# A change to a kernel

A Trainium2 kernel in Tile for eight cores. Each change is traced through the code before it is run; then its result is given, and at the end why.

## The inputs

From the reference program:

~~~python
kernel_name = 'mk_recurrent_d1_jaxref_r4_9e49bf'
~~~

The reference program's inputs, by name, type and shape, before any split over the cores:

~~~text
L0_attn_hidden_states: bfloat16 [4, 512, 512]
L0_attn_slope_rate: bfloat16 [16, 1, 1]
L0_attn_w_qkv: bfloat16 [6144, 512]
L0_attn_w_gate: bfloat16 [2048, 512]
L0_attn_w_out: bfloat16 [512, 2048]
L0_attn_norm_w: bfloat16 [2048]
L0_ffn_router_weight: bfloat16 [64, 512]
L0_ffn_router_bias: bfloat16 [64]
L0_ffn_expert_bias: bfloat16 [64, 512]
~~~

## The kernel

This version passes the check below.

~~~python
import concourse.bass as bass
import concourse.tile as tile
from concourse import mybir
from concourse.libnrt import (
    PhysicalAddress,
    get_dma_mask_from_physical,
    logical_to_physical_core_id,
)
from concourse.masks import make_identity
BF = mybir.dt.bfloat16
F32 = mybir.dt.float32
ACT = mybir.ActivationFunctionType
ALU = mybir.AluOpType
AX = mybir.AxisListType
POOL = mybir.EngineType.Pool
NH = 8
NT = 4
LN_EPS = 1e-5
RMS_EPS = 1e-6
def input_shard_spec():
    return {
        "L0_attn_hidden_states": (("core_a", "core_b"), None, None),
        "L0_attn_slope_rate": ("hbm", None, None),
        "L0_attn_w_qkv": ("hbm", None),
        "L0_attn_w_gate": ("hbm", None),
                "L0_attn_norm_w": ("hbm",),
            }
def _target(arm, rank):
    lg = arm.logical
    phys = logical_to_physical_core_id(
        lg - lg % 8 + rank, arm.node_id_4, trn_type="TRN2"
    )
    pa = PhysicalAddress.from_phys(phys)
    return pa, get_dma_mask_from_physical(arm.pa.phys, phys)
def kernel(tc, ins, outs):
    nc = tc.nc
    x = ins["L0_attn_hidden_states"]
    slope = ins["L0_attn_slope_rate"]
    wqkv = ins["L0_attn_w_qkv"]
    wgate = ins["L0_attn_w_gate"]
    wout = ins["L0_attn_w_out"]
    normw = ins["L0_attn_norm_w"]
    rw = ins["L0_ffn_router_weight"]
    rb = ins["L0_ffn_router_bias"]
    eb = ins["L0_ffn_expert_bias"]
    out = outs[0]
    with (
        tc.sbuf_pool(name="const", bufs=1) as cp,
        tc.sbuf_pool(name="work", bufs=2) as wp,
        tc.psum_pool(name="ps", bufs=1) as pp,
        tc.manual_schedule(),
    ):
        _body(tc, cp, wp, pp, x, slope, wqkv, wgate, wout, normw, rw, rb, eb, out)
def _body(tc, cp, wp, pp, x, slope, wqkv, wgate, wout, normw, rw, rb, eb, out):
    nc = tc.nc
    xt = cp.tile([128, NT, 512], BF, name="xt")
    slf = cp.tile([128, 8], F32, name="slf")
    nc.gpsimd.dma_start(
        out=slf[:], in_=slope.rearrange("h a b -> (a b) h").to_broadcast([128, 8])
    )
    for t in range(NT):
        eng = (nc.sync, nc.scalar)[t % 2]
        eng.dma_start(out=xt[:, t, :], in_=x[0, t * 128 : (t + 1) * 128, :])
    wq = cp.tile([128, NH, 4, 384], BF, name="wq")
    wg = cp.tile([128, 4, 1024], BF, name="wg")
    wo = cp.tile([128, 2 * NH, 512], BF, name="wo")
    rwt = cp.tile([128, 4, 64], BF, name="rwt")
    rwl = cp.tile([96, 512], BF, name="rwl")
    rbt = cp.tile([128, 64], BF, name="rbt")
    ebt = cp.tile([128, 512], BF, name="ebt")
    def load_head(h):
        nc.sync.dma_start(
            out=wq[:, h, :, :], in_=wqkv[h * 384 : (h + 1) * 384, :], transpose=True
        )
    def load_g(a, b):
        nc.sync.dma_start(
            out=wg[:, :, a * 128 : b * 128],
            in_=wgate[a * 128 : b * 128, :],
            transpose=True,
        )
    for h in range(2):
        nc.sync.dma_start(
            out=wq[:, h, :, 256:384],
            in_=wqkv[h * 384 + 256 : h * 384 + 384, :],
            transpose=True,
        )
    def load_qk(h):
        nc.sync.dma_start(
            out=wq[:, h, :, 0:256],
            in_=wqkv[h * 384 : h * 384 + 256, :],
            transpose=True,
        )
    load_qk(0)
    load_g(0, 2)
    load_qk(1)
    load_head(2)
    wo_src = []
    def load_wo(part):
        if part == 0:
            hb = nc.sync.partition_id() & 1
            for a in (hb * 1024, 1024 - hb * 1024):
                for b in (0, 512):
                    wo_src.append(nc.sync.snap(a + b))
        nc.sync.dma_start(
            out=wo[:, part * 4 : part * 4 + 4, :],
            in_=wout[:, bass.ds(wo_src[part], 512)],
            transpose=True,
        )
    def load_after(h):
        if h == 0:
            load_g(2, 4)
            load_head(3)
        if h == 1:
            load_head(4)
            load_g(4, 8)
        if h == 2:
            load_head(5)
            load_head(6)
        if h == 3:
            load_head(7)
        for part in {3: (0,), 4: (1, 2), 5: (3,)}.get(h, ()):
            load_wo(part)
    warm = cp.tile([128, 512], BF, name="warm")
    nc.vector.memset(warm[:], 0.0)
    ident = cp.tile([128, 128], BF, name="ident")
    make_identity(nc, ident[:])
    ones_col = cp.tile([128, 1], BF, name="ones_col")
    nc.vector.memset(ones_col[:], 1.0)
    wb = cp.tile([128, 2, 64], BF, name="wb")
    mhalf = cp.tile([128, 4], F32, name="mhalf")
    nc.vector.memset(mhalf[:], -0.5)
    epst = cp.tile([128, 1], F32, name="epst")
    nc.vector.memset(epst[:], LN_EPS)
    epsr = cp.tile([128, 1], F32, name="epsr")
    nc.vector.memset(epsr[:], 0.5 * RMS_EPS)
    dist = cp.tile([128, 256], F32, name="dist")
    nc.gpsimd.iota(
        dist[:, 0:128],
        pattern=[[-1, 128]],
        base=0,
        channel_multiplier=1,
        allow_small_or_imprecise_dtypes=True,
    )
    nc.gpsimd.iota(
        dist[:, 128:256],
        pattern=[[-1, 128]],
        base=-1,
        channel_multiplier=0,
        allow_small_or_imprecise_dtypes=True,
    )
    kdd = cp.tile([128, 1], F32, name="kdd")
    nc.vector.tensor_copy(kdd[:], dist[:, 127:128])
    nc.vector.tensor_scalar_min(dist[:, 0:128], dist[:, 0:128], 0.0)
    nc.scalar.preload_act_table_set("natural_log_exp_and_others")
    nc.gpsimd.dma_start(out=rwl[0:64, :], in_=rw[:, :])
    nc.gpsimd.dma_start(
        out=rwl[64:72, 0:128], in_=normw.rearrange("(h e) -> h e", e=128)
    )
    ps_warm = pp.tile([128, 512], F32, name="ps_warm", tag="sc", bufs=3)
    for i in range(9):
        if i == 5:
            pid_pe = nc.tensor.snap(nc.tensor.partition_id() & 1)
            own_pe = nc.tensor.snap(pid_pe * 256)
        nc.tensor.matmul(
            ps_warm[:], lhsT=warm[:, 0:128], rhs=warm[:], start=True, stop=True
        )
    st = cp.tile([128, NT, 6], F32, name="st")
    mv = cp.tile([128, NT, 2], F32, name="mv")
    rstd = cp.tile([128, NT], F32, name="rstd")
    ve = cp.tile([128, NT], F32, name="ve")
    xn = cp.tile([128, NT, 512], BF, name="xn")
    xnt = cp.tile([128, 4, 512], BF, name="xnt")
    mk = cp.tile([128, NH, 256], BF, name="mk")
    l128 = cp.tile([128, 8], F32, name="l128")
    kdec = cp.tile([128, 8], F32, name="kdec")
    nwh = cp.tile([128, 8], F32, name="nwh")
    def stats(t):
        nc.vector.bn_stats(out=st[:, t, :], in_=xt[:, t, :])
    def aggr(t):
        nc.vector.bn_aggr(out=mv[:, t, :], in_=st[:, t, :])
    def root_pool(t):
        nc.vector.tensor_scalar(
            ve[:, t : t + 1], mv[:, t, 1:2], LN_EPS, None, op0=ALU.add
        )
        nc.gpsimd.tensor_tensor(
            out=rstd[:, t : t + 1],
            in0=ve[:, t : t + 1],
            in1=mhalf[:, 0:1],
            op=ALU.pow,
        )
    def root_act(lo, hi, var, scale):
        nc.scalar.activation(
            ve[:, lo:hi], var, ACT.Ln, bias=epst[:], scale=scale
        )
        nc.scalar.activation(rstd[:, lo:hi], ve[:, lo:hi], ACT.Exp, scale=-0.5)
    nm1 = cp.tile([128, 1], F32, name="nm1")
    vs1 = cp.tile([128, 1], F32, name="vs1")
    junk = cp.tile([128, 512], BF, name="junk")
    def stats_act():
        nc.scalar.activation(
            junk[:], xt[:, 1, :], ACT.Copy, scale=-1.0 / 512, accum_out=nm1[:]
        )
        nc.scalar.activation(
            junk[:], xt[:, 1, :], ACT.Square, bias=nm1[:], accum_out=vs1[:]
        )
    def apply(t):
        nc.vector.tensor_scalar(
            xn[:, t, :],
            xt[:, t, :],
            nm1[:] if t == 1 else mv[:, t, 0:1],
            rstd[:, t : t + 1],
            op0=ALU.add if t == 1 else ALU.subtract,
            op1=ALU.mult,
        )
    def trans(t):
        ps_x = pp.tile([128, 4, 128], BF, name="ps_x", tag="proj", bufs=3)
        for k in range(4):
            nc.tensor.transpose(
                ps_x[:, k, :], xn[:, t, k * 128 : (k + 1) * 128], ident[:]
            )
        return ps_x
    def evac(t, ps_x):
        if t > 1:
            nc.vector.tensor_copy(xnt[:, :, t * 128 : (t + 1) * 128], ps_x[:])
        else:
            nc.scalar.copy(xnt[:, :, t * 128 : (t + 1) * 128], ps_x[:])
    dsl = cp.tile([128, NH, 256], F32, name="dsl")
    def mk_scale(lo, hi):
        for h in range(lo, hi):
            nc.gpsimd.tensor_scalar(
                dsl[:, h, :], dist[:], slf[:, h : h + 1], 0.0, op0=ALU.mult, op1=ALU.add
            )
    def mk_exp(lo, hi):
        nc.scalar.activation(mk[:, lo:hi, :], dsl[:, lo:hi, :], ACT.Exp)
    def mk_fix(lo, hi):
        nc.gpsimd.affine_select(
            out=mk[:, lo:hi, 0:128],
            in_=mk[:, lo:hi, 0:128],
            pattern=[[0, hi - lo], [1, 128]],
            compare_op=ALU.is_ge,
            fill=0.0,
            base=0,
            channel_multiplier=-1,
        )
    vv = cp.tile([128, NT, NH, 128], BF, name="vv")
    qT = cp.tile([128, NH, 512], BF, name="qT")
    kT = cp.tile([128, NH, 512], BF, name="kT")
    gw = cp.tile([128, NH, 512], BF, name="gw")
    hT = cp.tile([128, 2, 6, 256], BF, name="hT")
    hL = cp.tile([128, 2, 2, 256], BF, name="hL")
    sq = cp.tile([128, NH, 512], BF, name="sq")
    def v_part(ps, p, u, i):
        t = 2 * u + i
        for k in range(4):
            nc.tensor.matmul(
                ps[:, i, :, :],
                lhsT=xnt[:, k, t * 128 : (t + 1) * 128],
                rhs=wq[:, 2 * p : 2 * p + 2, k, 256:384],
                start=(k == 0),
                stop=(k == 3),
            )
    def v_tile(tag="proj"):
        return pp.tile([128, 2, 2, 128], F32, name="ps_v", tag=tag, bufs=3)
    def v_head(h):
        ps = pp.tile([128, NT, 128], F32, name="ps_v", tag="proj", bufs=3)
        for t in range(NT):
            for k in range(4):
                nc.tensor.matmul(
                    ps[:, t, :],
                    lhsT=xnt[:, k, t * 128 : (t + 1) * 128],
                    rhs=wq[:, h, k, 256:384],
                    start=(k == 0),
                    stop=(k == 3),
                )
        nc.scalar.activation(vv[:, :, h, :], ps[:], ACT.Silu)
    def v_act(p, u, ps):
        nc.scalar.activation(
            vv[:, 2 * u : 2 * u + 2, 2 * p : 2 * p + 2, :], ps[:], ACT.Silu
        )
    def proj(w):
        ps = pp.tile([128, 512], F32, name="ps_p", tag="proj", bufs=3)
        for k in range(4):
            nc.tensor.matmul(
                ps[:], lhsT=w(k), rhs=xnt[:, k, :], start=(k == 0), stop=(k == 3)
            )
        return ps
    def proj_k(h):
        ps = proj(lambda k: wq[:, h, k, 128:256])
        nc.scalar.activation(kT[:, h, :], ps[:], ACT.Silu)
    def proj_q(h):
        ps = proj(lambda k: wq[:, h, k, 0:128])
        nc.scalar.activation(qT[:, h, :], ps[:], ACT.Silu)
    def qk(h):
        proj_k(h)
        proj_q(h)
    def gate_mm(h):
        ps = proj(lambda k: wg[:, k, h * 128 : (h + 1) * 128])
        tg = wp.tile([128, 512], F32, name="tg")
        nc.scalar.activation(tg[:], ps[:], ACT.Tanh, scale=0.5)
        return tg
    def gate_w(h, tg):
        nc.vector.tensor_scalar(
            gw[:, h, :], tg[:], 1.0, nwh[:, h : h + 1], op0=ALU.add, op1=ALU.mult
        )
    def gate(h):
        gate_w(h, gate_mm(h))
    stats_act()
    stats(0)
    aggr(0)
    root_pool(0)
    mk_scale(0, 4)
    root_act(1, 2, vs1[:], 1.0 / 512)
    stats(2)
    aggr(2)
    root_act(2, 3, mv[:, 2, 1:2], 1.0)
    apply(0)
    xs = [trans(0)]
    evac(0, xs[0])
    stats(3)
    aggr(3)
    root_act(3, 4, mv[:, 3, 1:2], 1.0)
    ps_r = pp.tile([128, 4, 72], BF, name="ps_r", tag="misc", bufs=2)
    for k in range(4):
        n = 72 if k == 0 else 64
        nc.tensor.transpose(
            ps_r[:, k, 0:n],
            rwl[0:n, k * 128 : (k + 1) * 128],
            ident[0:n, 0:n],
        )
    v0 = v_tile("sc")
    for t in range(1, NT):
        apply(t)
        xs.append(trans(t))
        if t == 1:
            v_part(v0, 0, 0, 0)
    for t in range(1, NT):
        evac(t, xs[t])
    v_part(v0, 0, 0, 1)
    v1 = v_tile("sc")
    v_part(v1, 0, 1, 0)
    v_part(v1, 0, 1, 1)
    mk_exp(0, 4)
    nc.scalar.activation(l128[:], slf[:], ACT.Exp, scale=-128.0)
    nc.scalar.activation(kdec[:], slf[:], ACT.Exp, scale=kdd[:])
    nc.vector.tensor_copy(rwt[:], ps_r[:, :, 0:64])
    nc.vector.tensor_scalar(nwh[:], ps_r[:, 0, 64:72], 0.5, None, op0=ALU.mult)
    pid_v = nc.vector.snap(nc.vector.partition_id() & 1)
    own_v = nc.vector.snap(pid_v * 2)
    mk_scale(4, 8)
    mk_exp(4, 8)
    nc.gpsimd.dma_start(
        out=rbt[:], in_=rb.rearrange("(a e) -> a e", a=1).to_broadcast([128, 64])
    )
    mk_fix(0, 4)
    mk_fix(4, 8)
    for t in range(2):
        nc.gpsimd.dma_start(out=ebt[t * 64 : t * 64 + 64, :], in_=eb[:, :])
    qk(0)
    ps_l = pp.tile([128, 2, 64], F32, name="ps_l", tag="misc", bufs=2)
    for t in range(2):
        for k in range(4):
            nc.tensor.matmul(
                ps_l[:, t, :],
                lhsT=xnt[:, k, bass.ds(own_pe + t * 128, 128)],
                rhs=rwt[:, k, :],
                start=(k == 0),
                stop=(k == 3),
            )
    mx = cp.tile([128, 2], F32, name="mx")
    lg = cp.tile([128, 2, 64], F32, name="lg")
    for t in range(2):
        nc.vector.tensor_add(lg[:, t, :], ps_l[:, t, :], rbt[:])
    nc.vector.reduce_max(mx[:], lg[:], axis=AX.X)
    nc.vector.tensor_scalar(mx[:], mx[:], -0.5, None, op0=ALU.mult)
    th = cp.tile([128, 2, 64], F32, name="th")
    den = cp.tile([128, 2, 64], F32, name="den")
    ex = cp.tile([128, 2, 64], F32, name="ex")
    se = cp.tile([128, 2], F32, name="se")
    rs = cp.tile([128, 2], F32, name="rs")
    sw = cp.tile([128, 2], F32, name="sw")
    m8 = cp.tile([128, 2, 8], F32, name="m8")
    rest = cp.tile([128, 2, 64], F32, name="rest")
    wbt = cp.tile([128, 128], BF, name="wbt")
    gg = cp.tile([128, 2, 512], BF, name="gg")
    def router_tanh():
        for t in range(2):
            nc.scalar.activation(
                th[:, t, :],
                lg[:, t, :],
                ACT.Tanh,
                bias=mx[:, t : t + 1],
                scale=0.5,
            )
        nc.gpsimd.tensor_scalar(
            den[:], th[:], -1.0, 1.0, op0=ALU.mult, op1=ALU.add
        )
        nc.gpsimd.tensor_scalar(th[:], th[:], 1.0, None, op0=ALU.add)
    def router_exp():
        nc.vector.reciprocal(den[:], den[:])
    def router_sum():
        nc.vector.tensor_mul(ex[:], th[:], den[:])
        nc.vector.reduce_sum(se[:], ex[:], axis=AX.X)
    def router_topk():
        for t in range(2):
            nc.vector.max(out=m8[:, t, :], in_=ex[:, t, :])
            nc.vector.match_replace(
                out=rest[:, t, :],
                in_to_replace=m8[:, t, :],
                in_values=ex[:, t, :],
                imm_value=0.0,
            )
    def router_weights():
        nc.vector.reciprocal(rs[:], se[:])
        nc.vector.reduce_sum(sw[:], m8[:], axis=AX.X)
        nc.vector.tensor_mul(sw[:], sw[:], rs[:])
        nc.vector.tensor_sub(rest[:], ex[:], rest[:])
        for t in range(2):
            nc.vector.tensor_scalar(
                wb[:, t, :], rest[:, t, :], rs[:, t : t + 1], None, op0=ALU.mult
            )
    def router_tr():
        ps_w = pp.tile([128, 128], BF, name="ps_w", tag="misc", bufs=2)
        nc.tensor.transpose(ps_w[:], wb[:].rearrange("p a e -> p (a e)"), ident[:])
        nc.vector.tensor_copy(wbt[:], ps_w[:])
    def router_mm():
        ps_f = [
            pp.tile([128, 512], F32, name="ps_f", tag="misc", bufs=2) for _ in range(2)
        ]
        for t in range(2):
            nc.tensor.matmul(
                ps_f[t][:],
                lhsT=wbt[t * 64 : t * 64 + 64, :],
                rhs=ebt[t * 64 : t * 64 + 64, :],
                start=True,
                stop=True,
            )
        return ps_f
    def router_out(t, ps_f):
        fp = wp.tile([128, 512], F32, name="fp")
        nc.vector.scalar_tensor_tensor(
            fp[:],
            xn[:, bass.ds(own_v + t, 1), :].rearrange("p a f -> p (a f)"),
            sw[:, t : t + 1],
            ps_f[t][:],
            op0=ALU.mult,
            op1=ALU.add,
        )
        return fp
    def router_silu(t, fp):
        nc.scalar.activation(gg[:, t, :], fp[:], ACT.Silu)
    def ktr(h):
        ps = pp.tile([128, 3, 128], BF, name="ps_k", tag="sc", bufs=3)
        for j in range(3):
            nc.tensor.transpose(
                ps[:, j, :], kT[:, h, j * 128 : (j + 1) * 128], ident[:]
            )
        kd = wp.tile([128, 3, 128], BF, name="kd")
        nc.scalar.activation(kd[:], ps[:], ACT.Copy, scale=kdec[:, h : h + 1])
        return kd
    def ktd(h):
        kr = wp.tile([128, 3, 128], BF, name="kr")
        nc.sync.dma_start(out=kr[:], in_=kT[:, h, 0:384], transpose=True)
        load_after(h)
        return kr
    def kd_scale(h, kr):
        kd = wp.tile([128, 3, 128], BF, name="kds")
        nc.vector.tensor_scalar(kd[:], kr[:], kdec[:, h : h + 1], None, op0=ALU.mult)
        return kd
    def scores(h):
        qd = wp.tile([128, 3, 128], BF, name="qd")
        nc.vector.tensor_tensor(
            out=qd[:],
            in0=qT[:, h, 128:512].rearrange("p (a f) -> p a f", a=3),
            in1=mk[:, h : h + 1, 128:256].to_broadcast([128, 3, 128]),
            op=ALU.mult,
        )
        ps = pp.tile([128, 4, 128], F32, name="ps_a", tag="sc", bufs=3)
        for j in range(4):
            nc.tensor.matmul(
                ps[:, j, :],
                lhsT=kT[:, h, j * 128 : (j + 1) * 128],
                rhs=qT[:, h, j * 128 : (j + 1) * 128],
                start=True,
                stop=True,
            )
        pt = wp.tile([128, 4, 128], BF, name="pt")
        nc.vector.tensor_tensor(
            out=pt[:],
            in0=ps[:],
            in1=mk[:, h : h + 1, 0:128].to_broadcast([128, 4, 128]),
            op=ALU.mult,
        )
        return pt, qd
    def states(h, kd):
        ps = pp.tile([128, 3, 128], F32, name="ps_kv", tag="sc", bufs=3)
        for j in range(3):
            nc.tensor.matmul(
                ps[:, j, :], lhsT=kd[:, j, :], rhs=vv[:, j, h, :], start=True, stop=True
            )
        kv = wp.tile([128, 3, 128], BF, name="kv")
        nc.vector.tensor_copy(kv[:, 0, :], ps[:, 0, :])
        for j in (1, 2):
            nc.vector.scalar_tensor_tensor(
                kv[:, j, :],
                kv[:, j - 1, :],
                l128[:, h : h + 1],
                ps[:, j, :],
                op0=ALU.mult,
                op1=ALU.add,
            )
        return kv
    def mix(dst, h, blocks):
        pt, qd = pts[h]
        for j in blocks:
            nc.tensor.matmul(
                dst(j),
                lhsT=vv[:, j, h, :],
                rhs=pt[:, j, :],
                start=(j == blocks[0]),
                stop=(j == 0),
                skip_group_check=True,
            )
        for j in blocks:
            if j > 0:
                nc.tensor.matmul(
                    dst(j),
                    lhsT=kvs[h][:, j - 1, :],
                    rhs=qd[:, j - 1, :],
                    start=False,
                    stop=True,
                    skip_group_check=True,
                )
    def av_mm(h):
        ps = pp.tile([128, 512], F32, name="ps_o", tag="proj", bufs=3)
        mix(lambda j: ps[:, j * 128 : (j + 1) * 128], h, range(4))
        return ps
    def gated(h, ps):
        nc.vector.tensor_tensor(
            out=hT[:, :, h, :],
            in0=ps[:].rearrange("p (a f) -> p a f", a=2),
            in1=gw[:, h, :].rearrange("p (a f) -> p a f", a=2),
            op=ALU.mult,
        )
    def squared(h, ps):
        nc.scalar.activation(sq[:, h, :], ps[:], ACT.Square)
    def av(h):
        ps = av_mm(h)
        gated(h, ps)
        squared(h, ps)
    sqa = cp.tile([128, 512], F32, name="sqa")
    sqb = cp.tile([128, 512], BF, name="sqb")
    def add_sq(h):
        nc.gpsimd.tensor_tensor(
            out=sqb[:] if h == 6 else sqa[:],
            in0=sq[:, 0, :] if h == 1 else sqa[:],
            in1=sq[:, h, :],
            op=ALU.add,
        )
    def sums(ps_ss, src, first):
        for t in range(NT):
            nc.tensor.matmul(
                ps_ss[:, t : t + 1],
                lhsT=src[:, t * 128 : (t + 1) * 128],
                rhs=ones_col[:],
                start=(first and t == 0),
                stop=not first,
                skip_group_check=True,
            )
    hx = cp.tile([128, NH, 256], BF, name="hx")
    ssr = cp.tile([128, NT], F32, name="ssr")
    ssb = cp.tile([128, NT], F32, name="ssb")
    PROJ = (
        (0, 0, 256),
        (0, 256, 512),
        (1, 0, 128),
        (1, 128, 256),
        (1, 256, 384),
        (1, 384, 448),
        (1, 448, 512),
    )
    PIECES = ((0, 0, 128), (0, 128, 256)) + PROJ[1:]
    STORES = ((0, 0, 256), (0, 256, 512), (1, 0, 256), (1, 256, 512))
    stores = [cp.tile([128, 8, 256], BF, name=f"gath{i}") for i in range(4)]
    gath = [
        stores[2 * t + f0 // 256][:, :, f0 % 256 : (f1 - 1) % 256 + 1]
        for t, f0, f1 in PIECES
    ]
    is0 = nc.sync.partition_id() == 0
    RG = [list(range(8))]
    pts = {}
    kvs = {}
    fps = {}
    krs = {0: ktd(0)}
    kds = {}
    for h in range(7):
        if h > 0:
            proj_k(h)
            krs[h] = ktd(h)
            if h > 1:
                kvs[h - 1] = states(h - 1, kds[h - 1])
            if h == 2:
                router_exp()
            proj_q(h)
            if h == 1:
                kds[0] = kd_scale(0, krs[0])
                kvs[0] = states(0, kds[0])
            else:
                av(h - 1)
        if h == 0:
            v_act(0, 0, v0)
            v_act(0, 1, v1)
        if h == 5:
            router_tr()
        g = h if h < 6 else 7
        tg = gate_mm(g)
        if h == 1:
            av(0)
        pts[h] = scores(h)
        gate_w(g, tg)
        if h > 0:
            kds[h] = kd_scale(h, krs[h])
        if h > 0:
            (None, list, router_sum, router_topk, router_weights, list, list)[h]()
        if h == 0:
            router_tanh()
        if h == 5:
            ps_f = router_mm()
            fps[0] = router_out(0, ps_f)
        if h == 6:
            router_silu(0, fps[0])
            fps[1] = router_out(1, ps_f)
        if h > 0:
            v_head(h + 1)
        if h > 1:
            add_sq(h - 1)
    router_silu(1, fps[1])
    probe = cp.tile([1, 8], BF, name="probe")
    nc.gpsimd.tensor_copy(probe[:], vv[0:1, 0, 7, 0:8])
    with tc.collective(
        replica_groups=RG,
        shared_outs=[hx[:], ssr[:]] + [g_[:] for g_ in stores],
        sems=3 + len(PIECES),
    ) as cc:
        def send(*parts):
            for arm in tc.SwitchCoreId([POOL], n=256):
                rank = arm.logical % 8
                pa, mask = _target(arm, rank ^ 1)
                for dst, src, sem in parts:
                    cc.remote_dma(
                        dst,
                        src(rank),
                        remote_sem=cc.sems[sem],
                        pid=pa.pnc,
                        routing_id=pa.rid,
                        dma_engine_mask=mask,
                    )
        def heads(lo, hi, sem):
            if lo >= 6:
                src = lambda rank: hL[:, 1 - rank % 2, lo - 6 : hi - 6, :]
                return hx[:, lo:hi, :], src, sem
            return hx[:, lo:hi, :], lambda rank: hT[:, 1 - rank % 2, lo:hi, :], sem
        def send_heads(lo, hi, sem):
            send(heads(lo, hi, sem))
        ys = {}
        def oproj(i, heads, src, first=False, last=False, cols=None):
            t, f0, f1 = PROJ[i]
            lo, hi = cols or (0, f1 - f0)
            ps = ys[i][:, lo:hi]
            f0, f1 = f0 + lo, f0 + hi
            for n, h in enumerate(heads):
                if src == "own":
                    g_, hh = (hT, h) if h < 6 else (hL, h - 6)
                    lhsT = g_[
                        :, bass.ds(pid_pe, 1), hh, t * 128 : (t + 1) * 128
                    ].rearrange("p a f -> p (a f)")
                    w = wo[:, h, f0:f1]
                else:
                    lhsT = hx[:, h, t * 128 : (t + 1) * 128]
                    w = wo[:, 8 + h, f0:f1]
                nc.tensor.matmul(
                    ps,
                    lhsT=lhsT,
                    rhs=w,
                    start=(first and n == 0),
                    stop=(last and n == len(heads) - 1),
                    skip_group_check=True,
                )
        send(heads(0, 2, 0), heads(2, 4, 0), heads(4, 6, 0))
        proj_k(7)
        kvs[6] = states(6, kds[6])
        proj_q(7)
        kd = ktr(7)
        ys[0] = pp.tile([128, 512], F32, name="ps_y0", tag="sc", bufs=3)
        o6 = av_mm(6)
        squared(6, o6)
        o6n = cp.tile([128, 512], F32, name="o6n")
        nc.scalar.activation(o6n[:], o6[:], ACT.Copy, scale=nwh[:, 6:7])
        add_sq(6)
        oproj(0, range(2), "own", first=True)
        pts[7] = scores(7)
        kvs[7] = states(7, kd)
        tg6 = gate_mm(6)
        cc.wait_inc(cc.sems[0], 48, acquire=[hx[:, 0:6, :]])
        oproj(0, range(4), "prt")
        nc.vector.scalar_tensor_tensor(
            hL[:, :, 0, :],
            tg6[:].rearrange("p (a f) -> p a f", a=2),
            1.0,
            o6n[:].rearrange("p (a f) -> p a f", a=2),
            op0=ALU.add,
            op1=ALU.mult,
        )
        o7 = [
            pp.tile([128, 256], F32, name="ps_o7", tag="misc", bufs=2) for _ in range(2)
        ]
        for a in range(2):
            mix(
                lambda j: o7[a][:, (j - 2 * a) * 128 : (j - 2 * a + 1) * 128],
                7,
                range(2 * a, 2 * a + 2),
            )
            nc.scalar.activation(
                sq[:, 7, a * 256 : a * 256 + 256], o7[a][:], ACT.Square
            )
        for a in range(2):
            nc.vector.tensor_tensor(
                out=hL[:, a, 1, :],
                in0=o7[a][:],
                in1=gw[:, 7, a * 256 : a * 256 + 256],
                op=ALU.mult,
            )
        oproj(0, (4, 5), "prt")
        oproj(0, (2, 3), "own")
        ps_ss = pp.tile([128, 8], F32, name="ps_ss", tag="sc", bufs=3)
        sums(ps_ss, sqb, True)
        sums(ps_ss, sq[:, 7, :], False)
        nc.scalar.activation(
            ssb[:], ps_ss[:, 0:NT], ACT.Identity, bias=epsr[:], scale=1.0 / 2048
        )
        send((ssr[:], lambda rank: ssb[:], 2), heads(6, 8, 1))
        ys[1] = pp.tile([128, 512], F32, name="ps_y1", tag="sc", bufs=3)
        oproj(0, (4, 5), "own")
        oproj(1, range(6), "prt", first=True)
        oproj(0, (6, 7), "own")
        cc.wait_inc(cc.sems[1], 16, acquire=[hx[:, 6:8, :]])
        cc.wait_inc(cc.sems[2], 16, acquire=[ssr[:]])
        tot = cp.tile([128, 2], F32, name="tot")
        rr = [cp.tile([128, 1], F32, name=f"rr{t}") for t in range(2)]
        own2 = bass.ds(own_v, 2)
        nc.vector.tensor_add(tot[:], ssb[:, own2], ssr[:, own2])
        for t in range(2):
            nc.gpsimd.tensor_tensor(
                out=rr[t][:],
                in0=tot[:, t : t + 1],
                in1=mhalf[:, 0:1],
                op=ALU.pow,
            )
        for lo in (0, 128):
            oproj(0, (6, 7), "prt", last=True, cols=(lo, lo + 128))
        oproj(1, range(8), "own")
        oproj(1, (6, 7), "prt", last=True)
        for i in range(2, 7):
            ys[i] = pp.tile(
                [128, 512],
                F32,
                name=f"ps_y{i}",
                tag="proj" if i < 5 else "misc",
                bufs=3 if i < 5 else 2,
            )
        for i in range(2, 7):
            oproj(i, range(8), "own", first=True)
            oproj(i, range(8), "prt", last=True)
        def resid(t, f0, f1):
            return xt[:, bass.ds(own_v + t, 1), f0:f1].rearrange("p a f -> p (a f)")
        t1 = cp.tile([128, 256], BF, name="t1a")
        for lo in (0, 128):
            nc.vector.tensor_tensor(
                out=t1[:, lo : lo + 128],
                in0=ys[0][:, lo : lo + 128],
                in1=gg[:, 0, lo : lo + 128],
                op=ALU.mult,
            )
        for i in range(2):
            lo = i * 128
            nc.vector.scalar_tensor_tensor(
                gath[i][:, 0, :],
                t1[:, lo : lo + 128],
                rr[0][:],
                resid(0, lo, lo + 128),
                op0=ALU.mult,
                op1=ALU.add,
            )
        for i, (t, f0, f1) in enumerate(PROJ):
            if i == 0:
                continue
            t1 = wp.tile([128, f1 - f0], BF, name=f"t1{f1 - f0}")
            nc.vector.scalar_tensor_tensor(
                t1[:],
                ys[i][:, 0 : f1 - f0],
                rr[t][:],
                gg[:, t, f0:f1],
                op0=ALU.mult,
                op1=ALU.mult,
            )
            nc.vector.tensor_tensor(
                out=gath[i + 1][:, 0, :], in0=t1[:], in1=resid(t, f0, f1), op=ALU.add
            )
        for arm in tc.SwitchCoreId([POOL], n=256):
            rank = arm.logical % 8
            pa, mask = _target(arm, 0)
            for i in range(len(PIECES)):
                if rank == 0:
                    cc.wait_inc(cc.sems[3 + i], 80, acquire=[gath[i][:, 1:8, :]])
                else:
                    cc.remote_dma(
                        gath[i][:, rank, :],
                        gath[i][:, 0, :],
                        remote_sem=cc.sems[3 + i],
                        pid=pa.pnc,
                        routing_id=pa.rid,
                        dma_engine_mask=mask,
                    )
        ov = out.rearrange("b (h t p) f -> t p (b h) f", h=2, t=2)
        for i, (t, f0, f1) in enumerate(STORES):
            nc.sync.dma_start(out=ov[t, :, :, f0:f1], in_=stores[i][:], cond=is0)
~~~

## The check

Each version is built for the chip and then run in the instruction-level simulator with its race detector on. The run must end, and the outputs must be finite and agree with the reference within bounds. A version can fail by a data race, a semaphore race, a deadlock, NaN or inf, wrong values, a read of memory that it has not written, or a refusal by the build. The simulator fills memory that was never written with NaN and refuses most reads of bytes that still belong to an earlier tile. Tile gives a tile its slot at its first write; tiles of one tag take their slots in the order in which the code first writes them, while other ready work may be reordered; a deadlock over slots is found when the kernel is built.

## Change 1, to the kernel above

~~~diff
--- before.py
+++ after.py
@@ -179,14 +179,13 @@
     def aggr(t):
         nc.vector.bn_aggr(out=mv[:, t, :], in_=st[:, t, :])
     def root_pool(t):
-        nc.vector.tensor_scalar(
-            ve[:, t : t + 1], mv[:, t, 1:2], LN_EPS, None, op0=ALU.add
-        )
-        nc.gpsimd.tensor_tensor(
-            out=rstd[:, t : t + 1],
-            in0=ve[:, t : t + 1],
-            in1=mhalf[:, 0:1],
-            op=ALU.pow,
+        nc.gpsimd.tensor_scalar(
+            rstd[:, t : t + 1],
+            mv[:, t, 1:2],
+            LN_EPS,
+            -0.5,
+            op0=ALU.add,
+            op1=ALU.pow,
         )
     def root_act(lo, hi, var, scale):
         nc.scalar.activation(
@@ -311,9 +310,9 @@
     mk_scale(0, 4)
     root_act(1, 2, vs1[:], 1.0 / 512)
     stats(2)
+    apply(0)
     aggr(2)
     root_act(2, 3, mv[:, 2, 1:2], 1.0)
-    apply(0)
     xs = [trans(0)]
     evac(0, xs[0])
     stats(3)
@@ -567,7 +566,8 @@
                 skip_group_check=True,
             )
     hx = cp.tile([128, NH, 256], BF, name="hx")
-    ssr = cp.tile([128, NT], F32, name="ssr")
+    ssr = cp.tile([128, 2], F32, name="ssr")
+    sso = cp.tile([128, 2], F32, name="sso")
     ssb = cp.tile([128, NT], F32, name="ssb")
     PROJ = (
         (0, 0, 256),
@@ -737,23 +737,26 @@
         nc.scalar.activation(
             ssb[:], ps_ss[:, 0:NT], ACT.Identity, bias=epsr[:], scale=1.0 / 2048
         )
-        send((ssr[:], lambda rank: ssb[:], 2), heads(6, 8, 1))
+        nc.vector.tensor_copy(sso[:], ssb[:, bass.ds(own_v, 2)])
+        send(
+            (ssr[:], lambda rank: ssb[:, 2 - rank % 2 * 2 : 4 - rank % 2 * 2], 2),
+            heads(6, 8, 1),
+        )
         ys[1] = pp.tile([128, 512], F32, name="ps_y1", tag="sc", bufs=3)
         oproj(0, (4, 5), "own")
         oproj(1, range(6), "prt", first=True)
         oproj(0, (6, 7), "own")
         cc.wait_inc(cc.sems[1], 16, acquire=[hx[:, 6:8, :]])
         cc.wait_inc(cc.sems[2], 16, acquire=[ssr[:]])
-        tot = cp.tile([128, 2], F32, name="tot")
         rr = [cp.tile([128, 1], F32, name=f"rr{t}") for t in range(2)]
-        own2 = bass.ds(own_v, 2)
-        nc.vector.tensor_add(tot[:], ssb[:, own2], ssr[:, own2])
         for t in range(2):
-            nc.gpsimd.tensor_tensor(
-                out=rr[t][:],
-                in0=tot[:, t : t + 1],
-                in1=mhalf[:, 0:1],
-                op=ALU.pow,
+            nc.gpsimd.tensor_scalar(
+                rr[t][:],
+                ssr[:, t : t + 1],
+                sso[:, t : t + 1],
+                -0.5,
+                op0=ALU.add,
+                op1=ALU.pow,
             )
         for lo in (0, 128):
             oproj(0, (6, 7), "prt", last=True, cols=(lo, lo + 128))
~~~

### Trace

1. The diff, hunk by hunk.
 - `root_pool`: a VectorE add into `ve` and a GpSimd tensor-tensor power against `mhalf` become one GpSimd `tensor_scalar`, which reads `mv[:, t, 1:2]` and writes `rstd[:, t : t + 1]`.
 - Prologue: `apply(0)` moves ahead of `aggr(2)` and `root_act(2, 3, ...)`.
 - Tiles: `ssr` goes from [128, 4] to [128, 2], and a new `sso` [128, 2] F32 appears in `cp`.
 - Exchange: VectorE copies two columns of `ssb` into `sso`. The send on `cc.sems[2]` takes two columns chosen by rank instead of all four.
 - Tail: `tot`, `own2` and the VectorE add go. `rr[t]` comes from a GpSimd `tensor_scalar` over `ssr`, with `sso` as pointer scalar.

2. Is the new `root_pool` legal? Input and output are [128, 1] F32 in SBUF, since `mv` and `rstd` are both from `cp`. GpSimd has no route to PSUM, but no PSUM operand is here. The two scalars are immediates, `LN_EPS` and -0.5. The form with two scalars and two operators is already on this engine in `nc.gpsimd.tensor_scalar(den[:], th[:], -1.0, 1.0, ...)`, and `ALU.pow` was already used there in the tensor-tensor form. The printed code does not show the power inside a GpSimd `tensor_scalar`. The Trainium skill does not give an operator list per instruction, and nothing printed forbids the combination. The value is (var + 1e-5)^-0.5, as before.

3. Who supplied what the removed lines wrote? `ve[:, 0:1]` lost its writer. `root_pool` is called once, with t=0; `root_act` is called with (1,2), (2,3) and (3,4), and each call writes `ve[:, lo:hi]` before reading that same slice. Column 0 of `ve` therefore has no reader left. `mhalf` keeps its memset and has no reader, which is harmless: `junk` is likewise only written.

4. Does the GpSimd read of `mv` need an order that vanished? Formerly VectorE read `mv[:, 0, 1:2]` after its own `aggr(0)`. Now GpSimd reads it, a dependency across engines through a tile. Tile records the read after write and emits the semaphore. `aggr(2)` later writes `mv[:, 2, :]`, 2 floats starting at element 4, while the read is element 1; the bytes are disjoint. Were the tracker coarser than that, it would only add a wait of VectorE on GpSimd.

5. Can the moved `apply(0)` close a cycle? VectorE now runs `stats(0)`, `aggr(0)`, `stats(2)`, `apply(0)`, `aggr(2)`. `apply(0)` reads `mv[:, 0, 0:1]` and `rstd[:, 0:1]`. The latter comes from the GpSimd operation, which needs `aggr(0)` only and precedes `mk_scale(0, 4)` on its queue. Earlier GpSimd work is DMA issue, the identity, the iotas and such; none needs `aggr(2)`. ScalarE does `root_act(1, 2)` from `vs1`, then `root_act(2, 3)` after `aggr(2)`, then `evac(0)`. PE's `trans(0)` needs `apply(0)`. All edges point forward. For t=0 the operator is `ALU.subtract` with the mean from `mv`, so the values are untouched.

6. Which two columns of `ssb` leave each core? The source is `ssb[:, 2 - rank % 2 * 2 : 4 - rank % 2 * 2]`. For rank 0 it is 2:4; for rank 1 it is 0:2; for rank 7 it is 0:2. The target is `rank ^ 1`. Rank 1 has `own_v = 2`, so it owns row tiles 2 and 3, and receives rank 0's columns 2 and 3. Rank 0 owns tiles 0 and 1, and receives columns 0 and 1. This matches the head exchange, whose source is `hL[:, 1 - rank % 2, ...]`, the half that belongs to the partner.

7. Do shapes and counts fit? Source and destination are both [128, 2] F32, 8 bytes a partition. `ssr[:]` in `shared_outs` is the same tile at its new size, so every core agrees on its address. One remote DMA raises `cc.sems[2]`, and the wait is still 16. The Trainium skill makes only the full 16 mean that all data has landed, and no second transfer shares that semaphore. `cc.sems[1]` keeps its single transfer and its 16.

8. Does `sso` hold the right data before use? `ssb` is written in full, four columns, by the ScalarE `Identity` activation over `ps_ss[:, 0:NT]`. The copy reads `ssb[:, bass.ds(own_v, 2)]`, with `own_v` 0 or 2, snapped on VectorE and used on VectorE; 2+2 reaches exactly column 4. All of `sso` is written before either `rr` operation. The copy and the outgoing DMA both only read `ssb`, so they cannot conflict.

9. Is the local read of `ssr` ordered after the partner's write? `cc.wait_inc(cc.sems[2], 16, acquire=[ssr[:]])` stands ahead of both GpSimd operations, and `acquire` names the whole tile. The reader changed from VectorE to GpSimd, but the dependency hangs on the tile. No local instruction writes `ssr`. The `sso` operand comes from VectorE to GpSimd through a tile, so it carries a semaphore as well.

10. Could the new copy block VectorE against the exchange? On VectorE it follows the two `hL[:, a, 1, :]` multiplies, which the send of heads 6 and 7 needs, so those are already issued. The copy waits for `ssb`, hence for PE's `sums` and ScalarE. PE's matmuls before `sums` need `hx[:, 0:6, :]` from sems[0], already sent, and `hT`. Nothing up that chain needs `sso`. The next VectorE work, the `t1` multiply, comes after.

11. The value of `rr`: each side's `ssb` is sum/2048 + 0.5e-6, so the sum of the two carries 1e-6 and the power gives the same root as the old `tot` path. `ssr[:, t]` and `sso[:, t]` both denote own tile t. `sso` is an F32 [128, 1] pointer scalar beside an immediate, the mixture `mk_scale` already uses with `slf`. `rr[t]` is then read by VectorE across a tracked edge. Space changes by a few bytes a partition.

12. Weighing: no fault was found. The riskiest access is the GpSimd read of `ssr` at its new size and column meaning; `cc.wait_inc(cc.sems[2], 16, acquire=[ssr[:]])` closes its order, and the slice `2 - rank % 2 * 2` closes its meaning. A remaining doubt is whether the builder takes the power in GpSimd's `tensor_scalar`, on which no printed line speaks against it. The forecast is that the version passes.

Verdict before the run: it passes the check (chance of passing: 88 in 100).

### Result

The version was refused by the build.

~~~text
AssertionError: tensor_scalar on nc.gpsimd: op0=add and op1=pow must each be one of bypass, add, subtract, mult, max, min, is_equal, is_gt, is_ge, is_le, is_lt, the Pool engine's TENSOR_SCALAR op set (neuron-cc: NCC_IXCG966 "Instruction engine check failed (Pool)"; a bit-vector op pair is a Vector-engine-only form there, NCC_IBIR766). not_equal and the bit-vector ops run on nc.vector.tensor_scalar; divide, pow, mod and abs_max on neither engine's tensor_scalar
~~~

## Trying a fix

The message refuses a `tensor_scalar` on `nc.gpsimd` with `op0=add` and `op1=pow`: Pool's list for that instruction has `add` but not `pow`, and VectorE's `tensor_scalar` has no `pow` either. The change's rewritten `root_pool` has exactly this pair, over `mv[:, t, 1:2]` with `LN_EPS` and -0.5. The new loop that writes `rr[t][:]` from `ssr` and `sso` has it again, so both places need mending. The unchanged kernel took its power through `nc.gpsimd.tensor_tensor` against `mhalf`. A repair can split each pair into an add and that tensor-tensor power. Keeping both halves on GpSimd preserves the change's aim of taking the adds off VectorE; `ve` and a restored `tot` hold the sums. The `apply(0)` move and the two-column exchange stay.

~~~diff
--- before.py
+++ after.py
@@ -181,10 +181,11 @@
     def root_pool(t):
         nc.gpsimd.tensor_scalar(
-            rstd[:, t : t + 1],
-            mv[:, t, 1:2],
-            LN_EPS,
-            -0.5,
-            op0=ALU.add,
-            op1=ALU.pow,
+            ve[:, t : t + 1], mv[:, t, 1:2], LN_EPS, None, op0=ALU.add
+        )
+        nc.gpsimd.tensor_tensor(
+            out=rstd[:, t : t + 1],
+            in0=ve[:, t : t + 1],
+            in1=mhalf[:, 0:1],
+            op=ALU.pow,
         )
     def root_act(lo, hi, var, scale):
@@ -749,13 +750,13 @@
         cc.wait_inc(cc.sems[1], 16, acquire=[hx[:, 6:8, :]])
         cc.wait_inc(cc.sems[2], 16, acquire=[ssr[:]])
+        tot = cp.tile([128, 2], F32, name="tot")
         rr = [cp.tile([128, 1], F32, name=f"rr{t}") for t in range(2)]
+        nc.gpsimd.tensor_tensor(out=tot[:], in0=ssr[:], in1=sso[:], op=ALU.add)
         for t in range(2):
-            nc.gpsimd.tensor_scalar(
-                rr[t][:],
-                ssr[:, t : t + 1],
-                sso[:, t : t + 1],
-                -0.5,
-                op0=ALU.add,
-                op1=ALU.pow,
+            nc.gpsimd.tensor_tensor(
+                out=rr[t][:],
+                in0=tot[:, t : t + 1],
+                in1=mhalf[:, 0:1],
+                op=ALU.pow,
             )
         for lo in (0, 128):
~~~

No `pow` remains in a `tensor_scalar`. The GpSimd forms used all stand in the passing kernel: an add with `None` on `th`, a tensor-tensor add in `add_sq`, and the power against `mhalf`. `tot` costs 8 data bytes a partition and is written in full before use; `acquire=[ssr[:]]` still orders the read of `ssr`. The remaining risk is a second fault hidden by the refusal, in the two-column send or the moved `apply(0)`; steps 5 to 9 support both. Chance of passing: 91 in 100.

The patched version passed the check.

The passing run confirms the split of both powers and, as parts of one version, the earlier `apply(0)` and the two-column exchange; neither was tested alone, and nothing was run on a chip. The patch cures the fault. The split is one repair, not the only possible one: `root_act` already reaches a power of -0.5 on ScalarE through `ACT.Ln` and `ACT.Exp`, without `ALU.pow`. The patch gives up the fused form: `root_pool` issues two GpSimd instructions instead of one, and the `rr` part three instead of two. The additions stay off VectorE, and no printed `tensor_scalar` still holds `ALU.pow`.

## Why change 1 failed

The rule is the builder's, as its message states it: a `tensor_scalar` operator is judged by instruction and engine, so an operator accepted in one instruction form may be refused in another. Before the change these lines were legal because each power was a separate tensor-tensor operation whose exponent came from a tile. That VectorE did the additions did not matter: the patched version does them on GpSimd and is accepted. The message does not say which call stopped the build. `root_pool(0)` comes first in the code, so it is the likely one.

On a chip. The build refuses this version, so no program exists and nothing reaches a chip.

The trace in hindsight. Step 2 went wrong, and step 11 did not catch it. Step 2 asked whether the new `root_pool` is legal and leaned on two neighbours: `den`, a GpSimd `tensor_scalar` with `ALU.mult` and `ALU.add`, and the tensor-tensor `ALU.pow`. It joined them into a third form that neither shows, and closed on "nothing printed forbids the combination". Step 11 took `mk_scale` as cover for the operands of `rr`. Its pointer scalar beside an immediate matches, but its operators are also `mult` and `add`, so it says nothing of `pow`.

Every `tensor_scalar` printed in the kernel before the change uses only add, subtract, mult or (through `tensor_scalar_min`) min. Both powers went through `tensor_tensor`, with a column of `mhalf`, filled with -0.5, for the exponent. That detour was a hint, not proof. Step 12 did name this as the remaining doubt but called the read of `ssr` the riskiest. Steps 6, 8 and 9 on the exchange hold: the patched version keeps the two-column send and `sso`, and it passed.

To carry over. When an edit puts an operator into an instruction that did not hold it before, alone or as one of a pair, check it against the set allowed for that instruction on that engine. Moving this `tensor_scalar` to VectorE would not have helped, since the message refuses `pow` on both engines. `pow` accepted in `tensor_tensor` does not make `pow` legal in `tensor_scalar`.
